# A change to a kernel

A Trainium2 kernel in raw Bass. Each change is traced through the code before it is run; then its result is given, and at the end why.

## The inputs

From the reference program:

~~~python
kernel_name = 'mk_adaln_d1_jaxref_r8_4c14a4'
~~~

The reference program's inputs, by name, type and shape:

~~~text
L0_attn_x: float32 [8, 256, 128]
L0_attn_w_down_q: float32 [64, 128]
L0_attn_w_down_kv: float32 [64, 128]
L0_attn_w_up_q: float32 [1024, 64]
L0_attn_w_up_k: float32 [1024, 64]
L0_attn_w_up_v: float32 [1024, 64]
L0_attn_w_out: float32 [128, 1024]
L0_attn_ln_scale: float32 [128]
L0_attn_ln_bias: float32 [128]
L0_ffn_gate_w: float32 [64, 128]
L0_ffn_gate_bias: float32 [64]
L0_ffn_eg_w: float32 [64, 64, 128]
L0_ffn_eu_w: float32 [64, 64, 128]
L0_ffn_ed_w: float32 [64, 128, 64]
L0_ffn_sg_w: float32 [128, 128]
L0_ffn_su_w: float32 [128, 128]
L0_ffn_sd_w: float32 [128, 128]
L0_c: float32 [8, 128]
L0_wmod: float32 [128, 768]
~~~

## The kernel

This version passes the check below. Parts that the changes do not touch are left out, as marked.

~~~python
# ... lines 1 to 4 stand in the diff
F32 = mybir.dt.float32
F32R = mybir.dt.float32r
ALU = mybir.AluOpType
ACT = mybir.ActivationFunctionType
AX = mybir.AxisListType
ds = bass.ds
P = 128
B, SEQ, D = 8, 256, 128
T = B * SEQ
NT = T // P
CH = 512
NCH = T // CH
H, DH, DL = 16, 64, 64
NP = H // 2
E, INTER, K_EXP = 64, 64, 6
G, K_GRP = 8, 4
NPAIR = 1 + E // 2
WCOL = 512
WVAL = 384
LN_EPS = 1e-5
QK_SCALE = DH ** -0.5
TAKEN = -3e38
FILLER = -2e38
SWAP = [i ^ 1 for i in range(32)]
def bcast(ap, axis, n):
    return ap.unsqueeze(axis).to_broadcast([*ap.shape[:axis], n, *ap.shape[axis:]])
def wait(eng, sem, value):
    if isinstance(value, int) and value <= 0:
        return
    eng.wait_ge(sem, value)
def chunks(eng):
    yield 0
    with eng.Fori(1, NCH - 1) as c:
        yield c
# ... lines 39 to 45 stand in the diff
    for b in batches(eng):
        for j in range(NP):
            yield b * NP + j, b, j
def later(b, j, by):
    if j + by < 0:
        return None if isinstance(b, int) and b == 0 else (b - 1, j + by + NP)
# ... lines 52 to 57 stand in the diff
    with eng.Fori(1, (NPAIR - 1) // 2) as i:
        yield 2 * i, 0, i + 1
        yield 2 * i + 1, 1, i + 2
    yield NPAIR - 1, 0, None
# ... lines 62 to 68 stand in the diff
            return ctx.enter_context(nc.semaphore(name))
        x_sb = sb("x_sb", [P, NT, D])
        mod = sb("mod", [P, B, 6, D])
        ident = sb("ident", [P, P])
        gate_w = sb("gate_w", [P, E])
        gate_b = sb("gate_b", [P, E])
# ... lines 75 to 110 stand in the diff
            row_sum = [asb(f"row_sum{i}", [P, 4]) for i in range(2)]
# ... lines 112 to 142 stand in the diff
            h_hi = [msb(f"h_hi{i}", [P, CH], F32R) for i in range(4)]
            h_lo = [msb(f"h_lo{i}", [P, CH], F32R) for i in range(4)]
            y_t = [msb(f"y_t{i}", [P, CH]) for i in range(2)]
            y = [msb(f"y{i}", [P, 4, D]) for i in range(2)]
        ps = ctx.enter_context(nc.psum_tensor("ps", [P, 8, CH], F32))
        up_ps = [ps[:, i, :] for i in range(2)]
        s_ps = ps[:, 2:4, :].rearrange("p h (c k) -> p (h c) k", c=2)
# ... lines 150 to 155 stand in the diff
        in_names = ("x", "c_t", "w_mod", "w_down", "w_up", "wv_diag", "wo_t", "ln_col", "rope",
                    "ident", "gate_w", "gate_b")
        in_x = [sem(f"in_x{c}") for c in range(NCH)]
        in_s = {n: sem("in_" + n) for n in in_names[1:]}
        in_w = [sem("in_w_even"), sem("in_w_odd")]
        (c_silu, c_spread, mod_mm, mod_copied, mod_one, w_up_split_hi, w_up_split,
         wvo_mm, wvo_ready) = map(sem, (
# ... lines 163 to 168 left out
        up_mm, scaled_ready, swap_ready, sin_done, qk_ready, s_mm, max_ready, neg_ready, exp_done, \
            inv_ready, probs0_ready, probs1_ready, t_mm, t0_copied, t1_copied, kv_ready, pv_mm, mix_ready, fin_mm, \
            fin_copied, gated, x2_ready = map(sem, (
# ... lines 172 to 174 left out
        rs_a, rs_b, rs_c = ([sem(f"var_{k}"), sem(f"rstd_{k}")] for k in "abc")
        half_ready, sign_ready, size_ready, gate_ready = map(sem, (
            "half_ready", "sign_ready", "size_ready", "gate_ready"))
# ... lines 178 to 190 stand in the diff
                "silu_ready", "hu_ready", "he_ready", "hhi_ready", "hlo_ready", "down_mm"))
        yt_ready, y_mm, y_gated, y_ready, stored = map(sem, (
# ... lines 193 to 195 left out
        def _(sp):
            sp.dma_start(c_t[:, :], io["c_t"]).then_inc(in_s["c_t"], 16)
# ... lines 198 to 201 left out
            for name, tile in (("ident", ident), ("ln_col", ln_col), ("w_down", w_down), ("w_up", w_up),
                               ("rope", rope), ("wv_diag", wv_diag), ("wo_t", wo_t),
                               ("gate_w", gate_w)):
# ... lines 205 to 217 left out
        def _(pe):
            pe.wait_ge(c_spread, 1)
            pe.wait_ge(in_s["w_mod"], 16)
            for b in range(B):
                mm = pe.matmul(ps[:, b // 2, (b % 2) * 2 * D:(b % 2 + 1) * 2 * D], c_rep[:, b, :],
# ... lines 223 to 266 left out
            def score(n, b, j):
                pe.wait_ge(qk_ready, n + 1)
                for h in range(2):
                    wait(pe, exp_done, 4 * n - 2 + 2 * h)
                    r = slice(DH * h, DH * (h + 1))
                    for qh in range(2):
                        mm = pe.matmul(s_ps[:, 2 * h + qh, :], qk[j % 4][r, qh * P:(qh + 1) * P],
                                       qk[j % 4][r, SEQ:2 * SEQ], start=True, stop=True)
                    mm.then_inc(s_mm, 1)
            def turn(n, b, j):
                for h in range(2):
                    pe.wait_ge((probs0_ready, probs1_ready)[h], 2 * n + 2 if h == 0 else n + 1)
                    wait(pe, (t0_copied, t1_copied)[h], n)
                    for kh in range(2):
                        for qh in range(2):
                            at = kh * SEQ + qh * P
                            mm = pe.transpose(t_ps[h][:, at:at + P],
                                              probs[j % 2][:, 2 * h + qh, kh * P:(kh + 1) * P], ident[:, :])
                    mm.then_inc(t_mm, 1)
            def mix(n, b, j):
# ... lines 287 to 290 left out
                for kh in range(2):
                    for h in range(2):
                        mm = pe.matmul(o_ps[DL * h:DL * (h + 1), 0:SEQ], kv_now[:, kh, :],
                                       probs_t[j % 2][:, h, kh * SEQ:(kh + 1) * SEQ],
                                       start=(kh == 0), stop=(kh == 1))
                mm.then_inc(pv_mm, 1)
            def finish(n, b, j):
                pe.wait_ge(mix_ready, n + 1)
                if j == 0:
                    wait(pe, fin_copied, b)
                for qh in range(2):
                    mm = pe.matmul(f_ps[:, qh * D:(qh + 1) * D], mix_t[j % 2][:, qh * P:(qh + 1) * P],
# ... lines 303 to 333 stand in the diff
                                   start=(k == 0), stop=(k == 2))
                return mm
            def down(u, c, par, first, last):
                pe.wait_ge(hlo_ready, u + 1)
                wcols = slice(256, 384)
                for a, x, k in ((w_hi, h_hi, 0), (w_hi, h_lo, 1), (w_lo, h_hi, 2)):
# ... lines 340 to 374 stand in the diff
            for c in range(NCH):
                pe.wait_ge(yt_ready, c + 1)
                for k in range(4):
                    mm = pe.transpose(ps[:, c, k * P:(k + 1) * P], y_t[c % 2][:, k * P:(k + 1) * P],
                                      ident[:, :])
# ... lines 380 to 400 stand in the diff
            dve.tensor_copy(c_rep[:, :, :], c_t[:, :].unsqueeze(2).to_broadcast([P, B, P])
                            ).then_inc(c_spread, 1)
            dve.wait_ge(mod_copied, B // 2)
            dve.tensor_scalar(mod[:, :, 1, :], mod[:, :, 1, :], 1.0, None, ALU.add).then_inc(mod_one, 1)
            for c in range(NCH):
                dve.wait_ge(in_x[c], 16)
            dve.wait_ge(mod_one, 1)
# ... lines 408 to 446 left out
            for i, a in enumerate((2, 5)):
# ... lines 448 to 451 left out
                dve.scalar_tensor_tensor(gate_size[:, :, :], gate, 4.0, gate_sign[:, :, :], ALU.mult,
                                         ALU.mult).then_inc(size_ready, 1)
                dve.wait_ge(size_ready, i + 1)
# ... lines 455 to 460 stand in the diff
                wait(dve, qk_ready, n - 1)
                dve.tensor_tensor(scaled[j % 2][:, :].rearrange("p (a t) -> p a t", a=2),
                                  up_ps[j % 2].rearrange("p (a t) -> p a t", a=2),
                                  bcast(rope[:, 0, :], 1, 2), ALU.mult).then_inc(scaled_ready, 1)
# ... lines 465 to 474 left out
            def invert(n, b, j):
# ... lines 476 to 478 left out
                for i in range(2):
                    dve.tensor_scalar(probs[j % 2][:, i, :], probs[j % 2][:, i, :],
                                      inv_sum[j % 2][:, i:i + 1], None, ALU.mult).then_inc(probs0_ready, 1)
            def copy_t0(n, b, j):
                dve.wait_ge(t_mm, 2 * n + 1)
                wait(dve, pv_mm, n - 1)
                dve.tensor_copy(probs_t[j % 2][:, 0, :], t_ps[0]).then_inc(t0_copied, 1)
            def output(b):
                dve.wait_ge(fin_mm, NP * b + NP)
# ... lines 488 to 578 stand in the diff
            for p, par, loads in pairs(dve):
                for c in range(NCH):
                    u = p * NCH + c
                    if c == 2 and loads is not None:
                        wait(dve, down_mm, NCH * p)
                        round_weights(1 - par, 16 * loads)
                    dve.wait_ge(upx_mm, u + 1)
# ... lines 586 to 601 stand in the diff
                dve.tensor_tensor(y[c % 2][:, :, :].rearrange("p (b t) d -> p b t d", t=2),
                                  ps[:, c, :].rearrange("p (b t d) -> p b t d", t=2, d=D),
# ... lines 604 to 606 left out
                dve.tensor_tensor(y[c % 2][:, :, :], y[c % 2][:, :, :], x_sb[:, 4 * c:4 * c + 4, :],
                                  ALU.add).then_inc(y_ready, 1)
        @block.scalar
        def _(act):
# ... lines 611 to 623 left out
            for c in chunks(act):
                act.wait_ge(hT_mm, c + 1)
                wait(act, lat_mm, c)
                act.activation(hT[:, :], ps[:, 0, :], ACT.Identity, bias=ln_col[:, 1:2],
                               scale=ln_col[:, 0:1]).then_inc(hT_ready, 1)
# ... lines 629 to 642 left out
            def copy_t1(n, b, j):
                act.wait_ge(t_mm, 2 * n + 2)
                wait(act, pv_mm, n - 1)
                act.copy(probs_t[j % 2][:, 1, :], t_ps[1]).then_inc(t1_copied, 1)
            def copy_mix(n, b, j):
# ... lines 648 to 667 stand in the diff
                act.activation(silu_g[c][:, :], ring(u, c, 0), ACT.Silu).then_inc(silu_ready, 1)
            def split_high(u, c):
                act.wait_ge(he_ready, u + 1)
                wait(act, down_mm, u - 3)
                act.copy(h_hi[c][:, :], h_e[c][:, :]).then_inc(hhi_ready, 1)
# ... lines 673 to 685 stand in the diff
                wait(act, y_mm, c - 1)
                act.copy(y_t[c % 2][:, :], acc[c]).then_inc(yt_ready, 1)
# ... lines 688 to 702 stand in the diff
                inverse_root(rs_b, 4, c)
            pool.wait_ge(in_s["rope"], 16)
            def rotate(n, b, j):
                pool.wait_ge(swap_ready, n + 1)
                sw = swapped[j % 2][:, :].rearrange("p (a t) -> p a t", a=2)
                pool.tensor_tensor(sw, sw, bcast(rope[:, 1, :], 1, 2), ALU.mult).then_inc(sin_done, 1)
# ... lines 709 to 713 left out
            def normalise(n, b, j):
                pool.wait_ge(inv_ready, n + 1)
                pool.tensor_tensor(probs[j % 2][:, 2:4, :], probs[j % 2][:, 2:4, :],
                                   inv_sum[j % 2][:, 2:4].unsqueeze(2).to_broadcast([P, 2, SEQ]), ALU.mult
                                   ).then_inc(probs1_ready, 1)
            def latents_now(n, b, j):
                if j == 0:
                    wait(pool, pv_mm, n)
                    copy(kv_now[:, :, :].rearrange("p a d -> p (a d)"),
                         ckv_tok[:, ds(b * 2, 2), :].rearrange("p a d -> p (a d)")).then_inc(kv_ready, 1)
            def residual(b):
                pool.wait_ge(gate_ready, 1)
                pool.wait_ge(fin_copied, b + 1)
                pool.tensor_tensor(att_y[:, :, :], att_y[:, :, :],
                                   mod[:, ds(b, 1), 2, :].to_broadcast([P, 2, D]), ALU.mult
                                   ).then_inc(gated, 1)
# ... lines 730 to 735 stand in the diff
            for n, b, j in steps(pool):
                for stage, by in ((rotate, 3), (latents_now, 0), (normalise, 1)):
# ... lines 738 to 771 stand in the diff
def rope_tables():
    inv = 1.0 / 10000.0 ** (np.arange(0, DH, 2, dtype=np.float32) / DH)
# ... lines 774 to 810 left out
        at = slice(WVAL + INTER * (e % 2), WVAL + INTER * (e % 2 + 1))
# ... lines 812 to 825 left out
~~~

## The check

Each version is built for the chip and then run in the instruction-level simulator with its race detector on. The run must end, and the outputs must be finite and agree with the reference within bounds. A version can fail by a data race, a semaphore race, a deadlock, NaN or inf, wrong values, a read of memory that it has not written, or a refusal by the build. The simulator fills memory that was never written with NaN and refuses most reads of bytes that still belong to an earlier tile.

## Change 1, to the kernel above

~~~diff
--- before.py
+++ after.py
@@ -1,4 +1,5 @@
 from contextlib import ExitStack
+from itertools import count
 import numpy as np
 import concourse.bass as bass
 from concourse import mybir
@@ -39,7 +40,8 @@
     yield NCH - 1
 def batches(eng):
     yield 0
-    with eng.Fori(1, B - 1) as b:
+    yield 1
+    with eng.Fori(2, B - 1) as b:
         yield b
     yield B - 1
 def steps(eng):
@@ -52,6 +54,8 @@
     if j + by >= NP:
         return None if isinstance(b, int) and b == B - 1 else (b + 1, j + by - NP)
     return b, j + by
+def behind(b, by):
+    return not isinstance(b, int) or b >= by
 def pairs(eng):
     yield 0, 0, 1
     yield 1, 1, 2
@@ -62,7 +66,7 @@
 def adaln_kernel(nc, io, out):
     ctx = ExitStack()
     with ctx:
-        attn_mem, moe_mem = ExitStack(), ExitStack()
+        attn_mem, ahead_mem, moe_mem = ExitStack(), ExitStack(), ExitStack()
         def sb(name, shape, dt=F32, where=ctx):
             return where.enter_context(nc.sbuf_tensor(name, shape, dt))
         def sem(name):
@@ -75,36 +79,58 @@
         w_raw = [sb(f"w_raw{i}", [P, WCOL]) for i in range(2)]
         w_hi = [sb(f"w_hi{i}", [P, WCOL], F32R) for i in range(2)]
         w_lo = [sb(f"w_lo{i}", [P, WCOL], F32R) for i in range(2)]
-        stats = sb("stats", [P, 8, 6])
-        mv = sb("mv", [P, 8, 2])
-        var_eps = sb("var_eps", [P, 8])
-        rstd = sb("rstd", [P, 8])
-        unused = sb("unused", [P, 1])
+        ones = sb("ones", [P, CH], F32R)
+        stats = sb("stats", [P, 10, 6])
+        mv = sb("mv", [P, 10, 2])
+        var_eps = sb("var_eps", [P, 10])
+        rstd = sb("rstd", [P, 10])
+        unused = sb("unused", [P, P])
+        unused_pool = sb("unused_pool", [P, 1])
         one = sb("one", [P, 1])
-        minus_half = sb("minus_half", [P, 8])
+        minus_half = sb("minus_half", [P, 4])
+        h2_hi = sb("h2_hi", [P, T], F32R)
+        h2_lo = sb("h2_lo", [P, T], F32R)
+        comb_s = sb("comb_s", [P, T], F32R)
+        h2_now = sb("h2_now", [P, 2, D])
+        h2t_now = sb("h2t_now", [P, SEQ])
+        scores = sb("scores", [P, 2, E + 8])
+        chosen = sb("chosen", [P, 2, E + 8])
+        grp = sb("grp", [P, 2, 2 * G])
+        grp_chosen = sb("grp_chosen", [P, 2, 2 * G])
+        grp_top = sb("grp_top", [P, 2, 8])
+        grp_mask = sb("grp_mask", [P, 2, G])
+        exp_top = sb("exp_top", [P, 2, 8])
+        comb = sb("comb", [P, 2, E])
+        comb_sum = sb("comb_sum", [P, 2])
+        comb_inv = sb("comb_inv", [P, 2])
+        comb_2 = sb("comb_2", [P, 2, 2 * E])
+        combt_now = sb("combt_now", [P, SEQ])
         with attn_mem:
-            def asb(name, shape, dt=F32):
-                return sb(name, shape, dt, attn_mem)
-            h0 = asb("h0", [P, NT, D])
+            def asb(name, shape, dt=F32, where=attn_mem):
+                return sb(name, shape, dt, where)
             cq = asb("cq", [P, T], F32R)
             ckv = asb("ckv", [P, T], F32R)
             ckv_tok = asb("ckv_tok", [P, NT, DL])
+            w_up_hi = asb("w_up_hi", [P, 2, H * DH], F32R)
+            w_up_lo = asb("w_up_lo", [P, 2, H * DH], F32R)
+            w_vo = asb("w_vo", [P, NP, D])
+            h0 = asb("h0", [P, NT, D])
             hT = asb("hT", [P, CH])
             hn = asb("hn", [P, 4, D])
-            w_down = asb("w_down", [P, 2, 2 * DL])
-            w_up = asb("w_up", [P, 2, H * DH])
-            w_up_hi = asb("w_up_hi", [P, 2, H * DH], F32R)
-            w_up_lo = asb("w_up_lo", [P, 2, H * DH], F32R)
-            wv_diag = asb("wv_diag", [P, NP, P])
-            wo_t = asb("wo_t", [P, NP, D])
-            w_vo = asb("w_vo", [P, NP, D])
-            ln_col = asb("ln_col", [P, 2])
-            c_t = asb("c_t", [P, B])
-            c_rep = asb("c_rep", [P, B, P])
-            w_mod = asb("w_mod", [P, 6 * D])
             rope = asb("rope", [P, 2, SEQ])
+            with ahead_mem:
+                w_down = asb("w_down", [P, 2, 2 * DL], where=ahead_mem)
+                w_up = asb("w_up", [P, 2, H * DH], where=ahead_mem)
+                wv_diag = asb("wv_diag", [P, NP, P], where=ahead_mem)
+                wo_t = asb("wo_t", [P, NP, D], where=ahead_mem)
+                ln_col = asb("ln_col", [P, 2], where=ahead_mem)
+                c_t = asb("c_t", [P, B], where=ahead_mem)
+                c_rep = asb("c_rep", [P, B, P], where=ahead_mem)
+                w_mod = asb("w_mod", [P, 6 * D], where=ahead_mem)
+                gate_sign = asb("gate_sign", [P, B, D], where=ahead_mem)
+                gate_size = asb("gate_size", [P, B, D], where=ahead_mem)
+            scaled = [asb(f"scaled{i}", [P, CH]) for i in range(2)]
             swapped = [asb(f"swapped{i}", [P, CH]) for i in range(2)]
-            scaled = [asb(f"scaled{i}", [P, CH]) for i in range(2)]
             qk = [asb(f"qk{i}", [P, CH]) for i in range(4)]
             row_max = [asb(f"row_max{i}", [P, 4]) for i in range(2)]
             neg_max = [asb(f"neg_max{i}", [P, 4]) for i in range(2)]
@@ -112,31 +138,12 @@
             inv_sum = [asb(f"inv_sum{i}", [P, 4]) for i in range(2)]
             probs = [asb(f"probs{i}", [P, 4, SEQ]) for i in range(2)]
             probs_t = [asb(f"probs_t{i}", [P, 2, CH]) for i in range(2)]
-            gate_sign = asb("gate_sign", [P, B, D])
-            gate_size = asb("gate_size", [P, B, D])
             kv_now = asb("kv_now", [P, 2, DL])
             mix_t = [asb(f"mix_t{i}", [P, SEQ]) for i in range(2)]
             att_y = asb("att_y", [P, 2, D])
         with moe_mem:
             def msb(name, shape, dt=F32):
                 return sb(name, shape, dt, moe_mem)
-            h2 = msb("h2", [P, NT, D])
-            h2_t = msb("h2_t", [P, T])
-            h2_hi = msb("h2_hi", [P, T], F32R)
-            h2_lo = msb("h2_lo", [P, T], F32R)
-            comb_s = msb("comb_s", [P, T], F32R)
-            ones = msb("ones", [P, CH], F32R)
-            scores = msb("scores", [P, NT, E + 8])
-            chosen = msb("chosen", [P, NT, E + 8])
-            grp = msb("grp", [P, NT, 2 * G])
-            grp_chosen = msb("grp_chosen", [P, NT, 2 * G])
-            grp_top = msb("grp_top", [P, NT, 8])
-            grp_mask = msb("grp_mask", [P, NT, G])
-            exp_top = msb("exp_top", [P, NT, 8])
-            comb = msb("comb", [P, NT, E])
-            comb_sum = msb("comb_sum", [P, NT])
-            comb_inv = msb("comb_inv", [P, NT])
-            comb_2 = msb("comb_2", [P, NT, 2 * E])
             silu_g = [msb(f"silu_g{i}", [P, CH]) for i in range(4)]
             h_u = [msb(f"h_u{i}", [P, CH]) for i in range(4)]
             h_e = [msb(f"h_e{i}", [P, CH]) for i in range(4)]
@@ -150,6 +157,7 @@
         t_ps = [ps[:, 4 + i, :] for i in range(2)]
         o_ps = ps[:, 6, :]
         f_ps = ps[:, 7, 0:2 * D]
+        side_ps = ps[:, 6, SEQ:2 * SEQ]
         acc = [ps[:, 4 + i, :] for i in range(4)]
         def ring(u, c, r):
             return ps[:, (3 * c + r) % 4, :]
@@ -178,13 +186,13 @@
         st_c, ag_c, nm_c, ml_c, h2_ready, h2t_mm, h2t_ready, h2hi_ready, h2lo_ready = map(sem, (
             "st_c", "ag_c", "nm_c", "ml_c", "h2_ready", "h2t_mm", "h2t_ready", "h2hi_ready",
             "h2lo_ready"))
-        filler_ready, logit_mm, sig_ready, sc_ready, gm_ready, gtop, gtop_set, gpick, gmask_ready, \
-            masked_ready, etop, etop_set, epick, comb_ready, csum_ready, ceps, cinv, comb2_ready, \
-            combt_mm, comb_hi, combs_ready, ones_ready = map(sem, (
-                "filler_ready", "logit_mm", "sig_ready", "sc_ready", "gm_ready", "gtop", "gtop_set",
-                "gpick", "gmask_ready", "masked_ready", "etop", "etop_set", "epick", "comb_ready",
-                "csum_ready", "ceps", "cinv", "comb2_ready", "combt_mm", "comb_hi", "combs_ready",
-                "ones_ready"))
+        filler_ready, logit_mm, exp_ready, plus_ready, sig_ready, sc_ready, gm_ready, gtop, gtop_set, \
+            gpick, gmask_ready, masked_ready, etop, etop_set, epick, comb_ready, csum_ready, ceps, \
+            cinv, comb2_ready, combt_mm, combt_ready, comb_hi, combs_ready, ones_ready = map(sem, (
+                "filler_ready", "logit_mm", "exp_ready", "plus_ready", "sig_ready", "sc_ready",
+                "gm_ready", "gtop", "gtop_set", "gpick", "gmask_ready", "masked_ready", "etop",
+                "etop_set", "epick", "comb_ready", "csum_ready", "ceps", "cinv", "comb2_ready",
+                "combt_mm", "combt_ready", "comb_hi", "combs_ready", "ones_ready"))
         w_rounded, w_split, gate_mm, upx_mm, sel_mm, silu_ready, hu_ready, he_ready, \
             hhi_ready, hlo_ready, down_mm = map(sem, (
                 "w_rounded", "w_split", "gate_mm", "upx_mm", "sel_mm",
@@ -303,31 +311,50 @@
                                    w_vo[:, j, :], start=(j == 0 and qh == 0), stop=(j == NP - 1),
                                    skip_group_check=True)
                 mm.then_inc(fin_mm, 1)
+            def h2_turn(b):
+                pe.wait_ge(h2_ready, b + 1)
+                for k in range(2):
+                    mm = pe.transpose(side_ps[:, k * P:(k + 1) * P], h2_now[:, k, :], ident[:, :])
+                mm.then_inc(h2t_mm, 1)
+            def route(b):
+                pe.wait_ge(h2t_ready, b + 1)
+                for k in range(2):
+                    mm = pe.matmul(side_ps[:, k * E:(k + 1) * E], h2t_now[:, k * P:(k + 1) * P],
+                                   gate_w[:, :], start=True, stop=True)
+                mm.then_inc(logit_mm, 1)
+            def comb_turn(b, to):
+                pe.wait_ge(comb2_ready, b + 1)
+                for k in range(2):
+                    mm = pe.transpose(to[:, k * P:(k + 1) * P], comb_2[:, k, :], ident[:, :])
+                mm.then_inc(combt_mm, 1)
             for n in range(3):
                 project(n, 0, n)
             score(0, 0, 0)
+            pe.wait_ge(in_s["gate_w"], 16)
             for n, b, j in steps(pe):
+                side = None
+                if j == 0 and behind(b, 2):
+                    pe.wait_ge(mix_ready, n - 1)
+                    route(b - 2)
+                    side = (exp_ready, b - 1)
+                elif j == 6 and behind(b, 2):
+                    pe.wait_ge(mix_ready, n - 1)
+                    comb_turn(b - 2, side_ps)
+                    side = (combt_ready, b - 1)
+                elif j == 7 and behind(b, 1):
+                    pe.wait_ge(mix_ready, n - 1)
+                    h2_turn(b - 1)
+                    side = (h2t_ready, b)
                 for stage, by in ((score, 1), (mix, -1), (finish, -2), (project, 3), (turn, 0)):
                     at = later(b, j, by)
+                    if stage is mix and side:
+                        pe.wait_ge(*side)
                     if at:
                         stage(n + by, *at)
             mix(B * NP - 1, B - 1, NP - 1)
             finish(B * NP - 2, B - 1, NP - 2)
             finish(B * NP - 1, B - 1, NP - 1)
-            pe.wait_ge(fin_copied, B)
-            for c in range(NCH):
-                pe.wait_ge(h2_ready, c + 1)
-                for k in range(4):
-                    mm = pe.transpose(ps[:, c, k * P:(k + 1) * P], h2[:, 4 * c + k, :], ident[:, :])
-                mm.then_inc(h2t_mm, 1)
-            pe.wait_ge(in_s["gate_w"], 16)
-            for c in range(NCH):
-                pe.wait_ge(h2t_ready, c + 1)
-                for k in range(4):
-                    t = 4 * c + k
-                    mm = pe.matmul(ps[:, 4 + t // 8, (t % 8) * E:(t % 8 + 1) * E],
-                                   h2_t[:, t * P:(t + 1) * P], gate_w[:, :], start=True, stop=True)
-            mm.then_inc(logit_mm, 1)
+            route(B - 2)
             def product(bank, w, par, cols, c, first=True, last=True):
                 for a, x, k in ((w_hi, h2_hi, 0), (w_hi, h2_lo, 1), (w_lo, h2_hi, 2)):
                     mm = pe.matmul(bank, a[par][:, cols], x[:, c * CH:(c + 1) * CH],
@@ -340,35 +367,41 @@
                     mm = pe.matmul(acc[c], a[par][:, wcols], x[c][:, :], start=(first and k == 0),
                                    stop=(last and k == 2), skip_group_check=True)
                 mm.then_inc(down_mm, 1)
-            pe.wait_ge(h2lo_ready, NCH)
-            pe.wait_ge(sig_ready, 1)
-            pe.wait_ge(ones_ready, 1)
+            pe.wait_ge(ones_ready, 2)
             for p, par, _ in pairs(pe):
                 shared = isinstance(p, int) and p == 0
                 pe.wait_ge(w_split, p + 1)
                 for c in range(NCH):
                     u = p * NCH + c
                     wait(pe, he_ready, u - 1)
+                    if shared:
+                        pe.wait_ge(h2lo_ready, 2 * c + 2)
                     product(ring(u, c, 0), None, par, slice(0, 128), c).then_inc(gate_mm, 1)
+                    if shared and c == 2:
+                        pe.wait_ge(exp_ready, B - 1)
+                        h2_turn(B - 1)
+                    if shared and c == 3:
+                        route(B - 1)
                     wait(pe, silu_ready, u)
                     product(ring(u, c, 1), None, par, slice(128, 256), c).then_inc(upx_mm, 1)
                     wait(pe, hu_ready, u)
+                    if isinstance(p, int) and p == 1:
+                        pe.wait_ge(combs_ready, 2 * c + 2)
                     right = ones[:, :] if shared else comb_s[:, c * CH:(c + 1) * CH]
                     pe.matmul(ring(u, c, 2), w_hi[par][:, 384:512], right, start=True,
                               stop=True).then_inc(sel_mm, 1)
                     if shared and c < 2:
                         continue
+                    if isinstance(p, int) and p == 1 and c < 2:
+                        comb_turn(B - 2 + c, ps[:, 7, c * SEQ:(c + 1) * SEQ])
+                        if c == 0:
+                            pe.wait_ge(exp_ready, B)
+                        else:
+                            pe.wait_ge(combt_ready, B)
+                    if shared and c == 2:
+                        pe.wait_ge(t1_copied, B * NP)
                     down(u - 2, (c - 2) % 4, par if c >= 2 else 1 - par,
                          isinstance(p, int) and u - 2 < NCH, False)
-                if shared:
-                    pe.wait_ge(comb2_ready, 1)
-                    pe.wait_ge(he_ready, NCH)
-                    for k in range(NCH):
-                        for i in range(4):
-                            mm = pe.transpose(ps[:, k, i * P:(i + 1) * P], comb_2[:, 4 * k + i, :],
-                                              ident[:, :])
-                        mm.then_inc(combt_mm, 1)
-                    pe.wait_ge(combs_ready, NCH)
             U = NPAIR * NCH
             down(U - 2, 2, 0, False, True)
             down(U - 1, 3, 0, False, True)
@@ -380,21 +413,23 @@
                 mm.then_inc(y_mm, 1)
         @block.vector
         def _(dve):
+            word = count()
             def wait_by_memset(sem, value):
                 dve.wait_ge(sem, value)
-                dve.memset(unused[:, :], 0.0)
-            def layernorm_stats(src, k0, st, ag, rs, done):
-                for k in range(4):
+                at = next(word) % P
+                dve.memset(unused[:, at:at + 1], 0.0)
+            def layernorm_stats(src, k0, st, ag, rs, done, tiles=4):
+                for k in range(tiles):
                     dve.bn_stats(stats[:, k0 + k, :], src(k)).then_inc(st, 1)
-                wait_by_memset(st, 4 * done + 4)
-                for k in range(4):
+                wait_by_memset(st, tiles * done + tiles)
+                for k in range(tiles):
                     dve.bn_aggr(mv[:, k0 + k, :], stats[:, k0 + k, :]).then_inc(ag, 1)
-                dve.wait_ge(ag, 4 * done + 4)
-                dve.tensor_scalar(var_eps[:, k0:k0 + 4], mv[:, k0:k0 + 4, 1], LN_EPS, None, ALU.add
-                                  ).then_inc(rs[0], 1)
-            def normalise(dst, src, k0, rs, done, ready):
+                dve.wait_ge(ag, tiles * done + tiles)
+                dve.tensor_scalar(var_eps[:, k0:k0 + tiles], mv[:, k0:k0 + tiles, 1], LN_EPS, None,
+                                  ALU.add).then_inc(rs[0], 1)
+            def normalise(dst, src, k0, rs, done, ready, tiles=4):
                 dve.wait_ge(rs[1], done + 1)
-                for k in range(4):
+                for k in range(tiles):
                     dve.tensor_scalar(dst(k), src(k), mv[:, k0 + k, 0:1], rstd[:, k0 + k:k0 + k + 1],
                                       ALU.subtract, ALU.mult).then_inc(ready, 1)
             dve.wait_ge(c_silu, 1)
@@ -455,6 +490,8 @@
                 dve.scalar_tensor_tensor(gate, gate_size[:, :, :], 0.5, gate_sign[:, :, :], ALU.max,
                                          ALU.mult).then_inc(gate_ready, 1)
                 dve.wait_ge(gate_ready, i + 1)
+            dve.wait_ge(in_w[0], 16)
+            dve.tensor_copy(w_hi[0][:, :], w_raw[0][:, :]).then_inc(w_rounded, 1)
             dve.wait_ge(in_s["rope"], 16)
             def rotate(n, b, j):
                 dve.wait_ge(up_mm, n + 1)
@@ -488,91 +525,98 @@
                 dve.wait_ge(x2_ready, b + 1)
                 dve.tensor_tensor(att_y[:, :, :], f_ps.rearrange("p (t d) -> p t d", t=2),
                                   h0[:, ds(b * 2, 2), :], ALU.add).then_inc(fin_copied, 1)
+            def h2_stats(b):
+                wait_by_memset(x2_ready, b + 2)
+                layernorm_stats(lambda k: x_sb[:, ds(2 * b + k, 1), :], 8, st_c, ag_c, rs_c, b, 2)
+            def h2_scale(b):
+                wait(dve, h2t_mm, b)
+                normalise(lambda k: h2_now[:, k:k + 1, :], lambda k: x_sb[:, ds(2 * b + k, 1), :],
+                          8, rs_c, b, nm_c, 2)
+                dve.wait_ge(nm_c, 2 * b + 2)
+                dve.tensor_tensor(h2_now[:, :, :], h2_now[:, :, :],
+                                  mod[:, ds(b, 1), 4, :].to_broadcast([P, 2, D]), ALU.mult
+                                  ).then_inc(ml_c, 1)
+                dve.wait_ge(ml_c, b + 1)
+                dve.tensor_tensor(h2_now[:, :, :], h2_now[:, :, :],
+                                  mod[:, ds(b, 1), 3, :].to_broadcast([P, 2, D]), ALU.add
+                                  ).then_inc(h2_ready, 1)
+            sc = scores[:, :, 0:E]
+            by_group = sc.rearrange("p t (g e) -> p t g e", g=G)
+            def group_scores(b):
+                dve.wait_ge(exp_ready, b + 1)
+                dve.tensor_scalar(sc, sc, 1.0, None, ALU.add).then_inc(plus_ready, 1)
+                dve.wait_ge(plus_ready, b + 1)
+                dve.reciprocal(sc, sc).then_inc(sig_ready, 1)
+                dve.wait_ge(sig_ready, b + 1)
+                dve.tensor_tensor(sc, sc, bcast(gate_b[:, :], 1, 2), ALU.add).then_inc(sc_ready, 1)
+                dve.wait_ge(sc_ready, b + 1)
+                dve.tensor_reduce(grp[:, :, 0:G], by_group, AX.X, ALU.max).then_inc(gm_ready, 1)
+            def take(picked, top, of, n, keep, found, cleared, taken, b):
+                for k in range(2):
+                    dve.max(top[:, k, :], of[:, k, 0:n]).then_inc(found, 1)
+                dve.wait_ge(found, 2 * b + 2)
+                dve.memset(top[:, :, keep:8], FILLER).then_inc(cleared, 1)
+                wait_by_memset(cleared, b + 1)
+                for k in range(2):
+                    dve.match_replace(picked[:, k, :], top[:, k, :], of[:, k, :], TAKEN
+                                      ).then_inc(taken, 1)
+            def choose_groups(b):
+                wait_by_memset(gm_ready, b + 1)
+                take(grp_chosen, grp_top, grp, G, K_GRP, gtop, gtop_set, gpick, b)
+            def mask_groups(b):
+                dve.wait_ge(gpick, 2 * b + 2)
+                dve.tensor_scalar(grp_mask[:, :, :], grp_chosen[:, :, 0:G], TAKEN, None, ALU.is_equal
+                                  ).then_inc(gmask_ready, 1)
+                dve.wait_ge(gmask_ready, b + 1)
+                dve.tensor_tensor(by_group, by_group,
+                                  grp_mask[:, :, :].unsqueeze(3).to_broadcast([P, 2, G, E // G]),
+                                  ALU.mult).then_inc(masked_ready, 1)
+            def choose_experts(b):
+                wait_by_memset(masked_ready, b + 1)
+                take(chosen, exp_top, scores, E, K_EXP, etop, etop_set, epick, b)
+            def expert_weights(b):
+                dve.wait_ge(epick, 2 * b + 2)
+                dve.scalar_tensor_tensor(comb[:, :, :], chosen[:, :, 0:E], TAKEN, sc, ALU.is_equal,
+                                         ALU.mult).then_inc(comb_ready, 1)
+                dve.wait_ge(comb_ready, b + 1)
+                dve.tensor_reduce(comb_sum[:, :], comb[:, :, :], AX.X, ALU.add).then_inc(csum_ready, 1)
+                dve.wait_ge(csum_ready, b + 1)
+                dve.tensor_scalar(comb_sum[:, :], comb_sum[:, :], 1e-8, None, ALU.add).then_inc(ceps, 1)
+                dve.wait_ge(ceps, b + 1)
+                dve.reciprocal(comb_inv[:, :], comb_sum[:, :]).then_inc(cinv, 1)
+                dve.wait_ge(cinv, b + 1)
+                wait(dve, combt_mm, b)
+                for half in range(2):
+                    ins = dve.tensor_tensor(comb_2[:, :, half * E:(half + 1) * E], comb[:, :, :],
+                                            comb_inv[:, :].unsqueeze(2).to_broadcast([P, 2, E]),
+                                            ALU.mult)
+                ins.then_inc(comb2_ready, 1)
+            def comb_low(b):
+                dve.wait_ge(comb_hi, b + 1)
+                cs = comb_s[E:P, ds(b * SEQ, SEQ)]
+                dve.tensor_tensor(cs, combt_now[E:P, :], cs, ALU.subtract).then_inc(combs_ready, 1)
             for n in range(3):
                 rotate(n, 0, n)
             maximum(0, 0, 0)
             invert(0, 0, 0)
+            dve.wait_ge(in_s["gate_b"], 16)
+            dve.wait_ge(filler_ready, 3)
             for n, b, j in steps(dve):
                 for stage, by in ((copy_t0, -1), (maximum, 1), (rotate, 3), (invert, 1)):
                     at = later(b, j, by)
                     if at:
                         stage(n + by, *at)
-                if j == 1 and not (isinstance(b, int) and b == 0):
-                    output(b - 1)
+                for stage, when, by in ((comb_low, 7, 2), (group_scores, 0, 2), (output, 1, 1),
+                                        (choose_groups, 1, 2), (mask_groups, 2, 2), (h2_stats, 3, 1),
+                                        (choose_experts, 4, 2), (h2_scale, 5, 1),
+                                        (expert_weights, 5, 2)):
+                    if j == when and behind(b, by):
+                        stage(b - by)
             copy_t0(B * NP - 1, B - 1, NP - 1)
             output(B - 1)
-            dve.wait_ge(x2_ready, B + 1)
-            dve.wait_ge(mod_one, 2)
-            def stats_c(c):
-                layernorm_stats(lambda k: x_sb[:, 4 * c + k, :], 4 * (c % 2), st_c, ag_c, rs_c, c)
-            for c in range(NCH):
-                if c == 0:
-                    stats_c(0)
-                if c + 1 < NCH:
-                    stats_c(c + 1)
-                normalise(lambda k: h2[:, 4 * c + k, :], lambda k: x_sb[:, 4 * c + k, :],
-                          4 * (c % 2), rs_c, c, nm_c)
-                dve.wait_ge(nm_c, 4 * c + 4)
-                h2c = h2[:, 4 * c:4 * c + 4, :].rearrange("p (b t) d -> p b t d", t=2)
-                dve.tensor_tensor(h2c, h2c, bcast(mod[:, 2 * c:2 * c + 2, 4, :], 2, 2), ALU.mult
-                                  ).then_inc(ml_c, 1)
-                dve.wait_ge(ml_c, c + 1)
-                dve.tensor_tensor(h2c, h2c, bcast(mod[:, 2 * c:2 * c + 2, 3, :], 2, 2), ALU.add
-                                  ).then_inc(h2_ready, 1)
-            for c in range(NCH):
-                dve.wait_ge(h2t_ready, c + 1)
-                dve.tensor_copy(h2_hi[:, c * CH:(c + 1) * CH], h2_t[:, c * CH:(c + 1) * CH]
-                                ).then_inc(h2hi_ready, 1)
-            dve.wait_ge(in_w[0], 16)
-            dve.tensor_copy(w_hi[0][:, :], w_raw[0][:, :]).then_inc(w_rounded, 1)
-            dve.wait_ge(filler_ready, 3)
-            dve.wait_ge(sig_ready, 1)
-            dve.wait_ge(in_s["gate_b"], 16)
-            sc = scores[:, :, 0:E]
-            dve.tensor_tensor(sc, sc, bcast(gate_b[:, :], 1, NT), ALU.add).then_inc(sc_ready, 1)
-            dve.wait_ge(sc_ready, 1)
-            dve.tensor_reduce(grp[:, :, 0:G], sc.rearrange("p t (g e) -> p t g e", g=G), AX.X, ALU.max
-                              ).then_inc(gm_ready, 1)
-            dve.wait_ge(gm_ready, 1)
-            for t in range(NT):
-                dve.max(grp_top[:, t, :], grp[:, t, 0:G]).then_inc(gtop, 1)
-            dve.wait_ge(gtop, NT)
-            dve.memset(grp_top[:, :, K_GRP:8], FILLER).then_inc(gtop_set, 1)
-            dve.wait_ge(gtop_set, 1)
-            for t in range(NT):
-                dve.match_replace(grp_chosen[:, t, :], grp_top[:, t, :], grp[:, t, :], TAKEN
-                                  ).then_inc(gpick, 1)
-            dve.wait_ge(gpick, NT)
-            dve.tensor_scalar(grp_mask[:, :, :], grp_chosen[:, :, 0:G], TAKEN, None, ALU.is_equal
-                              ).then_inc(gmask_ready, 1)
-            dve.wait_ge(gmask_ready, 1)
-            dve.tensor_tensor(sc.rearrange("p t (g e) -> p t g e", g=G),
-                              sc.rearrange("p t (g e) -> p t g e", g=G),
-                              grp_mask[:, :, :].unsqueeze(3).to_broadcast([P, NT, G, E // G]), ALU.mult
-                              ).then_inc(masked_ready, 1)
-            dve.wait_ge(masked_ready, 1)
-            for t in range(NT):
-                dve.max(exp_top[:, t, :], scores[:, t, 0:E]).then_inc(etop, 1)
-            dve.wait_ge(etop, NT)
-            dve.memset(exp_top[:, :, K_EXP:8], FILLER).then_inc(etop_set, 1)
-            dve.wait_ge(etop_set, 1)
-            for t in range(NT):
-                dve.match_replace(chosen[:, t, :], exp_top[:, t, :], scores[:, t, :], TAKEN
-                                  ).then_inc(epick, 1)
-            dve.wait_ge(epick, NT)
-            dve.scalar_tensor_tensor(comb[:, :, :], chosen[:, :, 0:E], TAKEN, sc, ALU.is_equal, ALU.mult
-                                     ).then_inc(comb_ready, 1)
-            dve.wait_ge(comb_ready, 1)
-            dve.tensor_reduce(comb_sum[:, :], comb[:, :, :], AX.X, ALU.add).then_inc(csum_ready, 1)
-            dve.wait_ge(csum_ready, 1)
-            dve.tensor_scalar(comb_sum[:, :], comb_sum[:, :], 1e-8, None, ALU.add).then_inc(ceps, 1)
-            dve.wait_ge(ceps, 1)
-            dve.reciprocal(comb_inv[:, :], comb_sum[:, :]).then_inc(cinv, 1)
-            dve.wait_ge(cinv, 1)
-            for half in range(2):
-                ins = dve.tensor_tensor(comb_2[:, :, half * E:(half + 1) * E], comb[:, :, :],
-                                        comb_inv[:, :].unsqueeze(2).to_broadcast([P, NT, E]), ALU.mult)
-            ins.then_inc(comb2_ready, 1)
+            group_scores(B - 2)
+            choose_groups(B - 2)
+            h2_stats(B - 1)
             def round_weights(par, value):
                 dve.wait_ge(in_w[par], value)
                 dve.tensor_copy(w_hi[par][:, :], w_raw[par][:, :]).then_inc(w_rounded, 1)
@@ -586,16 +630,21 @@
                     dve.wait_ge(silu_ready, u + 1)
                     dve.tensor_tensor(h_u[c][:, :], ring(u, c, 1), silu_g[c][:, :], ALU.mult
                                       ).then_inc(hu_ready, 1)
+                    for stage, when, b in ((group_scores, 4, 7), (choose_experts, 5, 7),
+                                           (comb_low, 6, 6), (comb_low, 6, 7)):
+                        if isinstance(u, int) and u == when:
+                            stage(b)
                     dve.wait_ge(sel_mm, u + 1)
                     dve.wait_ge(hu_ready, u + 1)
                     wait(dve, hlo_ready, u - 3)
                     dve.tensor_tensor(h_e[c][:, :], ring(u, c, 2), h_u[c][:, :], ALU.mult
                                       ).then_inc(he_ready, 1)
-                if isinstance(p, int) and p == 0:
-                    for k in range(NCH):
-                        dve.wait_ge(comb_hi, k + 1)
-                        cs = comb_s[E:P, k * CH:(k + 1) * CH]
-                        dve.tensor_tensor(cs, ps[E:P, k, :], cs, ALU.subtract).then_inc(combs_ready, 1)
+                    for stage, when, b in ((h2_scale, 0, 7), (mask_groups, 1, 6),
+                                           (choose_experts, 2, 6), (expert_weights, 3, 6),
+                                           (choose_groups, 4, 7), (mask_groups, 4, 7),
+                                           (expert_weights, 5, 7)):
+                        if isinstance(u, int) and u == when:
+                            stage(b)
             for c in range(NCH):
                 dve.wait_ge(y_mm, c + 1)
                 wait(dve, stored, 16 * (c - 1))
@@ -648,20 +697,45 @@
                 act.wait_ge(pv_mm, n + 1)
                 wait(act, fin_mm, n - 1)
                 act.copy(mix_t[j % 2][:, :], o_ps[:, 0:SEQ]).then_inc(mix_ready, 1)
+            def copy_h2t(b):
+                act.wait_ge(h2t_mm, b + 1)
+                wait(act, logit_mm, b)
+                wait(act, h2lo_ready, b)
+                act.copy(h2t_now[:, :], side_ps).then_inc(h2t_ready, 1)
+            def h2_high(b):
+                act.wait_ge(h2t_ready, b + 1)
+                act.copy(h2_hi[:, ds(b * SEQ, SEQ)], h2t_now[:, :]).then_inc(h2hi_ready, 1)
+            def logit_exp(b):
+                act.wait_ge(logit_mm, b + 1)
+                wait(act, comb2_ready, b)
+                act.activation(scores[:, :, 0:E], side_ps[:, 0:2 * E].rearrange("p (t e) -> p t e", e=E),
+                               ACT.Exp, scale=-1.0).then_inc(exp_ready, 1)
+            def copy_combt(b, of):
+                act.wait_ge(combt_mm, b + 1)
+                wait(act, combs_ready, b)
+                act.copy(combt_now[:, :], of).then_inc(combt_ready, 1)
+            def comb_high(b):
+                act.wait_ge(combt_ready, b + 1)
+                act.copy(comb_s[:, ds(b * SEQ, SEQ)], combt_now[:, :]).then_inc(comb_hi, 1)
             exponent(0, 0, 0)
             for n, b, j in steps(act):
+                if j == 0 and behind(b, 2):
+                    logit_exp(b - 2)
+                elif j == 6 and behind(b, 2):
+                    copy_combt(b - 2, side_ps)
+                elif j == 7 and behind(b, 1):
+                    copy_h2t(b - 1)
                 for stage, by in ((copy_t1, -1), (exponent, 1), (copy_mix, -1)):
                     at = later(b, j, by)
                     if at:
                         stage(n + by, *at)
+                if j == 6 and behind(b, 2):
+                    comb_high(b - 2)
+                elif j == 7 and behind(b, 1):
+                    h2_high(b - 1)
             copy_t1(B * NP - 1, B - 1, NP - 1)
             copy_mix(B * NP - 1, B - 1, NP - 1)
-            for c in range(NCH):
-                act.wait_ge(h2t_mm, c + 1)
-                act.copy(h2_t[:, c * CH:(c + 1) * CH], ps[:, c, :]).then_inc(h2t_ready, 1)
-            act.wait_ge(logit_mm, 1)
-            act.activation(scores[:, :, 0:E], ps[:, 4:6, :].rearrange("p a (t e) -> p (a t) e", e=E),
-                           ACT.Sigmoid).then_inc(sig_ready, 1)
+            logit_exp(B - 2)
             def silu(u, c):
                 act.wait_ge(gate_mm, u + 1)
                 wait(act, hu_ready, u - 3)
@@ -673,13 +747,19 @@
             for p, par, _ in pairs(act):
                 first = isinstance(p, int) and p == 0
                 for c in range(NCH):
-                    silu(p * NCH + c, c)
+                    u = p * NCH + c
+                    silu(u, c)
+                    if isinstance(u, int) and u == 2:
+                        copy_h2t(B - 1)
+                        h2_high(B - 1)
+                    if isinstance(u, int) and u == 3:
+                        logit_exp(B - 1)
+                    if isinstance(u, int) and u == 5:
+                        for k in range(2):
+                            copy_combt(B - 2 + k, ps[:, 7, k * SEQ:(k + 1) * SEQ])
+                            comb_high(B - 2 + k)
                     if not (first and c == 0):
-                        split_high(p * NCH + c - 1, (c - 1) % 4)
-                if first:
-                    for k in range(NCH):
-                        act.wait_ge(combt_mm, k + 1)
-                        act.copy(comb_s[:, k * CH:(k + 1) * CH], ps[:, k, :]).then_inc(comb_hi, 1)
+                        split_high(u - 1, (c - 1) % 4)
             split_high(NPAIR * NCH - 1, 3)
             for c in range(NCH):
                 act.wait_ge(down_mm, (NPAIR - 1) * NCH + c + 1)
@@ -688,15 +768,21 @@
         @block.gpsimd
         def _(pool):
             pool.memset(minus_half[:, :], -0.5).then_inc(half_ready, 1)
-            pool.memset(att_y[:, :, :], 0.0).then_inc(x2_ready, 1)
+            pool.memset(unused_pool[:, :], 0.0).then_inc(x2_ready, 1)
+            pool.memset(scores[:, :, E:E + 8], FILLER).then_inc(filler_ready, 1)
+            pool.memset(grp[:, :, G:2 * G], FILLER).then_inc(filler_ready, 1)
+            pool.memset(combt_now[:, :], 1.0).then_inc(filler_ready, 1)
+            pool.wait_ge(filler_ready, 3)
+            for k in range(2):
+                pool.tensor_copy(ones[:, k * SEQ:(k + 1) * SEQ], combt_now[:, :]).then_inc(ones_ready, 1)
             pool.memset(one[:, :], 1.0).then_inc(half_ready, 1)
             pool.wait_ge(half_ready, 2)
             def copy(to, of):
                 return pool.tensor_tensor(to, of, one[:, 0:1].to_broadcast([P, of.shape[1]]), ALU.mult)
-            def inverse_root(rs, k0, done):
+            def inverse_root(rs, k0, done, tiles=4):
                 pool.wait_ge(rs[0], done + 1)
-                at = slice(k0, k0 + 4)
-                pool.tensor_tensor(rstd[:, at], var_eps[:, at], minus_half[:, at], ALU.pow
+                at = slice(k0, k0 + tiles)
+                pool.tensor_tensor(rstd[:, at], var_eps[:, at], minus_half[:, 0:tiles], ALU.pow
                                    ).then_inc(rs[1], 1)
             for c in chunks(pool):
                 inverse_root(rs_a, 0, c)
@@ -730,6 +816,16 @@
                 pool.wait_ge(gated, b + 1)
                 pool.tensor_tensor(x_sb[:, ds(b * 2, 2), :], att_y[:, :, :], x_sb[:, ds(b * 2, 2), :],
                                    ALU.add).then_inc(x2_ready, 1)
+            def h2_low(b):
+                pool.wait_ge(h2hi_ready, b + 1)
+                cols = ds(b * SEQ, SEQ)
+                pool.tensor_tensor(h2_lo[:, cols], h2t_now[:, :], h2_hi[:, cols], ALU.subtract
+                                   ).then_inc(h2lo_ready, 1)
+            def weights_low(p, par):
+                pool.wait_ge(w_rounded, p + 1)
+                pool.tensor_tensor(w_lo[par][:, 0:WVAL], w_raw[par][:, 0:WVAL], w_hi[par][:, 0:WVAL],
+                                   ALU.subtract).then_inc(w_split, 1)
+            weights_low(0, 0)
             for n in range(3):
                 rotate(n, 0, n)
             normalise(0, 0, 0)
@@ -738,34 +834,24 @@
                     at = later(b, j, by)
                     if at:
                         stage(n + by, *at)
-                if j == 2 and not (isinstance(b, int) and b == 0):
+                if j == 2 and behind(b, 1):
                     residual(b - 1)
+                if j == 4 and behind(b, 1):
+                    inverse_root(rs_c, 8, b - 1, 2)
+                if j == 0 and behind(b, 2):
+                    h2_low(b - 2)
             residual(B - 1)
-            for c in range(NCH):
-                inverse_root(rs_c, 4 * (c % 2), c)
-            pool.wait_ge(fin_mm, B * NP)
-            pool.memset(scores[:, :, E:E + 8], FILLER).then_inc(filler_ready, 1)
-            pool.memset(grp[:, :, G:2 * G], FILLER).then_inc(filler_ready, 1)
-            pool.memset(h_u[0][:, :], 1.0).then_inc(filler_ready, 1)
-            pool.wait_ge(filler_ready, 3)
-            pool.tensor_copy(ones[:, :], h_u[0][:, :]).then_inc(ones_ready, 1)
-            def weights_low(p, par):
-                pool.wait_ge(w_rounded, p + 1)
-                pool.tensor_tensor(w_lo[par][:, 0:WVAL], w_raw[par][:, 0:WVAL], w_hi[par][:, 0:WVAL],
-                                   ALU.subtract).then_inc(w_split, 1)
-            for c in range(NCH):
-                pool.wait_ge(h2hi_ready, c + 1)
-                cols = slice(c * CH, (c + 1) * CH)
-                pool.tensor_tensor(h2_lo[:, cols], h2_t[:, cols], h2_hi[:, cols], ALU.subtract
-                                   ).then_inc(h2lo_ready, 1)
+            h2_low(B - 2)
+            inverse_root(rs_c, 8, B - 1, 2)
             def split_low(u, c):
                 pool.wait_ge(hhi_ready, u + 1)
                 wait(pool, down_mm, u - 3)
                 pool.tensor_tensor(h_lo[c][:, :], h_e[c][:, :], h_hi[c][:, :], ALU.subtract
                                    ).then_inc(hlo_ready, 1)
-            weights_low(0, 0)
             for p, par, loads in pairs(pool):
                 for c in range(NCH):
+                    if isinstance(p, int) and p == 0 and c == 2:
+                        h2_low(B - 1)
                     split_low(p * NCH + c, c)
                     if c == 1 and loads is not None:
                         weights_low(p + 1, 1 - par)
~~~

### Trace

1. The diff, in order.
 - `batches` peels batch 1, and `behind(b, by)` is new.
 - SBUF: h2, router and `ones` buffers move to `ctx` at two-tile size. Setup weights move to `ahead_mem`, closed before `scaled` and `swapped`.
 - PSUM: `side_ps` is bank 6, columns 256:512.
 - Semaphores: `exp_ready`, `plus_ready` and `combt_ready` are new.
 - PE: `h2_turn`, `route` and `comb_turn` run in the attention loop, with tails in pairs 0 and 1.
 - DVE: stats, routing and `comb_low` are staged per batch. Tails sit at u = 0 to 6.
 - ACT: `copy_h2t`, `h2_high`, `logit_exp`, `copy_combt`, `comb_high`. Tails sit at u = 2, 3 and 5.
 - Pool: fillers and `ones` move early; `h2_low`, `inverse_root(..., 2)` and `weights_low(0, 0)` move.

2. Space and aliasing. `cq`, `ckv`, `ckv_tok`, `w_up_hi`, `w_up_lo`, `w_vo` and `h0` take 8+8+4+8+8+4+8 = 48 KiB. The MoE buffers take 40+4+4 = 48 KiB over the same range. `silu_g` lies on `cq`, last read by PE projections, and `act.wait_ge(gate_mm, u + 1)` follows those in PE order. `y_t` and `y` lie on `h0`, whose last reader is `output(B - 1)`, long before `down_mm` reaches its last values. Permanent buffers are about 80 KiB and attention about 90 KiB, far below 208 KiB.

3. Does `scaled` on `w_down`/`w_up` meet a live reader? `dve.wait_ge(up_mm, n + 1)` follows the PE's latent matmuls. The `w_up` splitting and `w_vo` setup lines are left out, so nothing is built on them.

4. Bank 6 in the loop, b = 2, j = 0, n = 16. PE waits `mix_ready` 15, so `copy_mix(14)` has read `o_ps`. `route(0)` writes `side_ps`; ACT runs `logit_exp(0)`, making `exp_ready` 1; PE waits `(exp_ready, 1)` before `mix(15)`. At j = 6 the pair is `combt_ready` 1, and at j = 7 `h2t_ready` 2. Each side read is fenced before the next `mix`. The Trainium skill's PSUM page says two engines must be kept apart by bank and quadrant rather than by address; these waits do that.

5. Could the attention loop stall? `output(b-1)` at j = 1 feeds `residual(b-1)` at j = 2, making `x2_ready` b+1, which is exactly what `h2_stats(b-1)` waits for at j = 3. `inverse_root` at j = 4 feeds `h2_scale` at j = 5, ahead of `h2_turn` at j = 7. `expert_weights(b-2)` at j = 5 feeds `comb_turn(b-2)` at j = 6. `comb_low(b-2)` at j = 7 follows `comb_high(b-2)` at j = 6. No cycle; the last batch, b = 7, has the same pattern.

6. Count of `combs_ready` after the loop. `comb_low` runs for b = 2 (first trip of `Fori(2, B - 1)`) to 7, on batches 0 to 5, one increment each: value 6. Batches 6 and 7 are left to the tail.

7. Pair 0. u = 0: PE needs `h2lo_ready` 2, already supplied. u = 2: `h2_turn(7)` needs `h2_ready` 8, from `h2_scale(7)` after DVE's u = 0. ACT at u = 2 runs `copy_h2t(7)`, `h2_high(7)`, then `split_high(1)`. Pool passes `split_low(1)` and `weights_low`, then `h2_low(7)` gives `h2lo_ready` 8, which PE's u = 3 needs. `route(7)` and `logit_exp(7)` follow. DVE runs `expert_weights(6)` after u = 3: `comb2_ready` 7. Pair 0 proceeds.

8. Pair 1, u = 4. `comb_turn(6, ps[:, 7, 0:256])` passes on `comb2_ready` 7, making `combt_mm` 7. PE waits `exp_ready` 8, which ACT has given, then does `down(2)`. `combs_ready` 2 is satisfied.

9. u = 5. PE issues gate, up and selector products (`combs_ready` 4 is satisfied), then `comb_turn(7, ...)` waiting `comb2_ready` 8. DVE does `hu(5)`, `choose_experts(7)`, `he(5)`, `expert_weights(7)`; its `combt_mm` 7 is there, so `comb2_ready` 8 arrives and `combt_mm` becomes 8. PE then waits `pe.wait_ge(combt_ready, B)`, that is 8.

10. Who supplies `combt_ready` 8? ACT at u = 5, after `silu(5)`, loops k = 0, 1. For k = 0, `copy_combt(6)` waits `combt_mm` 7 and `combs_ready` 6: both hold, so `combt_ready` is 7, and `comb_high(6)` makes `comb_hi` 7. For k = 1, `copy_combt(7)` runs `wait(act, combs_ready, b)` with b = 7. The value is 6, so `comb_low(6)` must have run.

11. Where does `comb_low(6)` run? The DVE table has `(comb_low, 6, 6)`, inside u = 6, after `dve.wait_ge(upx_mm, u + 1)` (7) and `dve.wait_ge(silu_ready, u + 1)` (7). `silu(6)` stands behind the blocked `copy_combt(7)` in ACT's FIFO stream. `upx_mm` 7 stands behind PE's wait for `combt_ready` 8. Are these u values integers? Pair 1 is yielded as `1, 1, 2`, so u is 4 to 7 and every branch is active. No other printed line increments `combs_ready`.

12. The closed ring is: ACT waits `combs_ready` 7; DVE needs `silu_ready` 7 and `upx_mm` 7; ACT and PE supply those only after `copy_combt(7)`. It depends on counts and program order alone, not timing.

13. Bank 7 at the same place. `copy_combt(6)` reads columns 0:256 while `comb_turn(7)` may write 256:512. PE waits only `comb2_ready` 8 there, and the chain behind it (`exp_ready`, `epick`, `combt_mm` 7) contains no completion of `copy_combt(6)`. This is a same-bank pair that nothing orders. In time, DVE's long `choose_experts(7)` and `expert_weights(7)` lie between, after `silu(5)`, so overlap is unlikely; the bytes are disjoint. It is a real weakness, but possible rather than certain.

14. Other operands. Pool touches only SBUF in `h2_low` and `weights_low`. `ones` is filled by two copies and PE waits `ones_ready` 2. `comb_low` uses partitions 64:128 for all operands. Exp, add one and reciprocal reproduce the sigmoid, `exp(-x)` coming from `scale=-1.0`.

15. Weighing: the ring at u = 5/6 is met on every schedule. The bank 7 pair comes slightly earlier but depends on overlap or on a strict bank rule. The forecast is a run that never ends, with ACT at `combs_ready` 7, PE at `combt_ready` 8 and DVE at `upx_mm` 7.

Verdict before the run: it deadlocks (chance of passing: 3 in 100).

### Result

The version failed with a data race.

~~~text
PsumBankConflict: PSUM bank conflict (core 0): PE WRITE(ps) and the earlier Activation READ(ps) both use PSUM bank 7, partitions 0-31, and nothing orders them: the earlier instruction is Activation instruction #461 and engine PE is only synchronized with Activation instructions through #460.
Prior Instruction I-4098 : ACT TensorCopy wait:S[combs_ready]>=6 out=[dt.float32@combt_now_set:[[256, 128], [1, 256]]] in=[dt.float32@ps_set+3584:[[4096, 128], [1, 256]]]  update:S[combt_ready]++1
Current Instruction I-1567 :  PE Matmult wait:S[comb2_ready]>=8 out=[dt.float32@ps_set+3840:[[4096, 128], [1, 128]]] in=[dt.float32@ident_set:[[128, 128], [1, 128]], dt.float32@comb_2_set:[[256, 128], [1, 128]]] start_tensor_calc=True stop_tensor_calc=True is_transpose=True tile_size=(128, 128) tile_position=(0, 0) 
~~~

## Trying a fix

Step 13 found it: PE's `comb_turn(7)` waits only `comb2_ready` 8, while ACT #461, `copy_combt(6)`, still reads bank 7; PE knows ACT through #460. PE needs `combt_ready` 7. Steps 10 to 12's ring also stands, so `comb_low(6)` must move to u = 5.

~~~diff
--- before.py
+++ after.py
@@ -394,4 +394,5 @@
                         continue
                     if isinstance(p, int) and p == 1 and c < 2:
+                        pe.wait_ge(combt_ready, B - 2 + c)
                         comb_turn(B - 2 + c, ps[:, 7, c * SEQ:(c + 1) * SEQ])
                         if c == 0:
@@ -632,5 +633,5 @@
                                       ).then_inc(hu_ready, 1)
                     for stage, when, b in ((group_scores, 4, 7), (choose_experts, 5, 7),
-                                           (comb_low, 6, 6), (comb_low, 6, 7)):
+                                           (comb_low, 5, 6), (comb_low, 6, 7)):
                         if isinstance(u, int) and u == when:
                             stage(b)
~~~

The new waits are 6 and 7: the first already holds, the second comes from `copy_combt(6)`, which needs only `combt_mm` 7 and `combs_ready` 6. `comb_low(6)` at u = 5 needs `comb_hi` 7, issued after `silu(5)`, so `combs_ready` reaches 7 before `copy_combt(7)` needs it, and 8 before PE's u = 7. The remaining risk is a fault later in pair 1, or wrong values, that the stopped run never showed; the counts recounted there close. Chance of passing: 86 in 100.

The patched version passed the check.

The run confirms both hunks together; neither was tested alone, and the patched version was not run on a chip. The race is cured. The new wait at c == 0 adds nothing, since PE already waited for `combt_ready` 6 at b = 7, j = 6. Given up: `comb_turn(7)` beside `copy_combt(6)`, and `he(5)` ahead of `comb_low(6)`. "must move to u = 5" is too strong: a second `combt_now` buffer could also open the ring.

## Why change 1 failed

The rule is the Trainium skill's PSUM page: engines are kept apart by bank and quadrant, so disjoint columns do not help. Before the change each chunk's four transposes filled a bank of their own, and ACT copied it only after `combt_mm` k + 1.

A chip is exposed: an overlap raises `PSUM_COLLISION` and can spoil the read, though DVE's work makes overlap unlikely. By program order the ring would also hang it (not run).

The trace in hindsight. Step 15 went wrong. It ranked the ring first and called the bank 7 pair one that "depends on overlap or on a strict bank rule". Step 13 had already found the exact pair and that no completion of `copy_combt(6)` stands behind `comb2_ready` 8. What went unchecked is that the race detector judges ordering, so no overlap in time is needed: both instructions execute on every schedule, and the pair is as certain as the ring.

PE's order decides which comes first. `comb_turn(B - 2 + c, ...)` stands before `pe.wait_ge(combt_ready, B)`, so the conflicting write issues before PE blocks. Step 15 itself said that the pair comes slightly earlier, and step 4 had cited the bank and quadrant rule.

The ring holds on recount: `combs_ready` is 6 after the loop, and no printed line of the failing version raises it before u = 6. The run stopped before reaching it, so no run showed it; the patched version has neither fault. Step 15 misplaces DVE's stop in that ring, and step 12 leaves out the wait that comes first. At c == 2 of pair 1, `wait(dve, down_mm, NCH * p)` comes before the `upx_mm` wait and needs 4, while PE has done only `down(0)` to `down(2)` and holds `down(3)` behind `combt_ready` 8. DVE would therefore stop at `down_mm` 4, not at `upx_mm` 7, and the ring closes all the same. Steps 6 and 10 hold, and so does step 13's finding that nothing orders the pair. Apart from the two faults, step 1 is wrong to give all the moved buffers two-tile size: `ones`, `h2_hi`, `h2_lo` and `comb_s` keep the sizes that they had.

To carry over. When two engines use one PSUM bank on the same quadrant, look for waits, direct or through other engines, that order every such pair of accesses; disjoint columns do not excuse a missing one. For two transposes packed into halves of a bank, either the first half's reader waits for both writes, or the second write waits for that reader. If a deadlock is also found, check whether the unordered access issues before the blocking wait, since the detector reports it without any overlap in time.
